# A change to a kernel

A Trainium2 kernel in raw Bass. Each change is traced through the code before it is run; then its result is given, and at the end why.

## The kernel

This version passes the check below. Parts that the changes do not touch are left out, as marked.

~~~python
from contextlib import ExitStack
import numpy as np
import concourse.bass as bass
from concourse import mybir
F32 = mybir.dt.float32
F32R = mybir.dt.float32r
I32 = mybir.dt.int32
U32 = mybir.dt.uint32
ALU = mybir.AluOpType
ACT = mybir.ActivationFunctionType
AX = mybir.AxisListType
B, F, D, N, DENSE = 512, 32, 32, 128, 16
TOP1, TOP2 = 512, 256
STACK = 64 + DENSE + 1
TOP_LOADS = 6
P = 128
BT = P // D
GB = 16
DT = P // GB
TILES = B // BT
TG = 4
GROUPS = TILES // TG
COLS = TG * P
KP = 5
SH = P // F
BANK = 512
HB = BANK // N
NK = F // HB
RING = 6
SLOTS = 3
BUFS = 3
LASTK = KP - 1
WHOLE = 1
SPLIT = KP - WHOLE
WARM_UP = 10
FIRST_ROWS = SLOTS * TG
PICKS = {"first": 0, 0: 1, 1: 2, 2: 3, 3: 4, 4: 5}
PICK_ORDER = (4, 0, 1, 2, 3)
W1_LOADS = 4
ACT_BANKS = ((0, 1, 3, 5, 6),) * TG
DVE_BANKS = tuple(tuple(k for k in range(NK) if k not in a) for a in ACT_BANKS)
FOLD = 6
HALVES = 2
def signals(banks, g, u, k):
    if k < 0:
        g, u, k = (g, u - 1, k + NK) if u else (g.plus(-1), TG - 1, k + NK)
    return g.times(sum(map(len, banks)), sum(map(len, banks[:u])) + sum(x <= k for x in banks[u]))
class Group:
    def __init__(self, i, r):
        self.i, self.r = (i if 0 <= r < SLOTS else i + r // SLOTS), r % SLOTS
    def plus(self, n):
        return Group(self.i, self.r + n)
    def times(self, k, add=0):
        return self.i * (SLOTS * k) + (self.r * k + add)
    def uses(self, k):
        return self.i * k + k
def wait(engine, semaphore, value):
    if not isinstance(value, int) or value > 0:
        engine.wait_ge(semaphore, value)
def over_groups(engine, body):
    body(Group(0, 0), 0)
    body(Group(0, 1), 1)
    loops = (GROUPS - 2) // SLOTS - 1
    with engine.Fori(0, loops) as i:
        for r in range(2, 2 + SLOTS):
            body(Group(i, r), None)
    for g in range(2 + SLOTS * loops, GROUPS):
        body(Group(g // SLOTS, g % SLOTS), g)
LAST = Group((GROUPS - 1) // SLOTS, (GROUPS - 1) % SLOTS)
def tower(nc, ids, bounds, copy_of, ones_of_b, picks, table, dense_x, dense_w, w0a, w0b, w1, wt1, wt2, bt2, wt3, y):
    ctx = ExitStack()
    with ctx:
        def sb(name, shape, dt=F32):
            return ctx.enter_context(nc.sbuf_tensor(name, shape, dt))
        def sem(name):
            return ctx.enter_context(nc.semaphore(name))
        et = nc.dram_tensor("et_scratch", [2 * F, B * D], F32, kind="Internal").ap()
# ... lines 78 to 81 left out
        rows = sb("rows", [P, TILES + TG], U32)
# ... lines 83 to 88 left out
        z_hi = sb("z_hi", [P, KP, COLS], F32R)
        z_lo = sb("z_lo", [P, KP, COLS], F32R)
# ... lines 91 to 98 left out
        prod = sb("prod", [P, BUFS, F // 2, N, 2])
        csum = sb("csum", [P, SLOTS, N, TG])
# ... lines 101 to 103 left out
        h0 = sb("h0", [P, B])
        dense_x_sb = sb("dense_x_sb", [STACK, B])
        dense_w_sb = sb("dense_w_sb", [STACK, TOP1])
        dense_x_r = sb("dense_x_r", [STACK, B], F32R)
        dense_w_r = sb("dense_w_r", [STACK, TOP1], F32R)
        h0_hi = sb("h0_hi", [P, B], F32R)
        h0_lo = sb("h0_lo", [P, B], F32R)
        h1 = sb("h1", [P, B])
        c1_end = sb("c1_end", [P, TG, N])
        wt1_sb = sb("wt1_sb", [P, 2, TOP1])
        wt1_hi = sb("wt1_hi", [P, 2, TOP1], F32R)
        wt1_lo = sb("wt1_lo", [P, 2, TOP1], F32R)
        wt2_sb = sb("wt2_sb", [P, TOP1 // P, TOP2])
        bt2_sb = sb("bt2_sb", [P, TOP2 // P])
        wt3_sb = sb("wt3_sb", [P, TOP2 // P])
        y_sb = sb("y_sb", [1, B])
        w1_raw, w0_raw = (prod[:, b, :, :, :].rearrange("p a n t -> p (a n t)").rearrange("p (h n) -> p h n", n=N)
                          for b in (2, 1))
        c_hi, c_lo = c_both[:, :, 0:COLS], c_both[:, :, COLS:2 * COLS]
        w0a_sb = w0_raw[:, 0:KP, :]
        w0b_sb = w0_raw[:, KP:2 * KP, :]
        a1_hi, a1_lo = (x[:, 0:TOP1 // P * HB, :].rearrange("p (k h) n -> p k (h n)", h=HB) for x in (w1_hi, w1_lo))
        a2 = second[:, 0:2, :]
        wt2_hi, wt2_lo = (x[:, 0:2, :].rearrange("p a (k n) -> p (a k) n", n=TOP2) for x in (z_hi, z_lo))
        h1_hi, h1_lo = z_hi[:, 3, :], z_lo[:, 3, :]
        ps_y = ctx.enter_context(nc.psum_tensor("ps_y", [P, RING, BANK], F32))
        ps_c = ctx.enter_context(nc.psum_tensor("ps_c", [P, COLS], F32))
        ps_h1 = ctx.enter_context(nc.psum_tensor("ps_h1", [P, B], F32))
        ids_in = sem("ids_in")
        w0_in = sem("w0_in")
        w1_in = [sem(f"w1_in{n}") for n in range(W1_LOADS)]
        top_in = sem("top_in")
# ... lines 136 to 156 left out
        l0_done = sem("l0_done")
# ... lines 158 to 161 left out
        h0_done = sem("h0_done")
        y_ready = sem("y_ready")
        act_scaled = sem("act_scaled")
        dve_scaled = sem("dve_scaled")
        folded = sem("folded")
# ... lines 167 to 173 left out
        stacked_rest = sem("stacked_rest")
        h1_lo_ready = sem("h1_lo_ready")
        last_h1_lo = sem("last_h1_lo")
        top_hi_ready = sem("top_hi_ready")
        top_lo_ready = sem("top_lo_ready")
        a1_hi_ready = sem("a1_hi_ready")
        a1_lo_ready = sem("a1_lo_ready")
        mm_top = sem("mm_top")
        act_top = sem("act_top")
        y_out = sem("y_out")
        block = ctx.enter_context(nc.Block())
        def buffer_of(g, u):
            return (TG * g.r + u) % BUFS
        def before(g, u, n=1):
            return (g, u - n) if u >= n else (g.plus(-1), u + TG - n)
        def bank_of(g, u, k):
            return (NK * (TG * g.r + u) + k) % RING
        free = [ps_y[:, bank_of(LAST, TG - 1, k), :] for k in range(NK - RING, NK)]
        ps_a1, ps_a2, ps_out = [ps_c[:, :]] + free[:3], free[3:5], free[5]
        early, late = slice(0, GB * (GROUPS - 1)), slice(GB * (GROUPS - 1), B)
        @block.sync
        def _(sp):
            sp.dma_start(ids_sb[:, :], ids).then_inc(ids_in, 16)
            sp.dma_start(bounds_sb[:, :], bounds).then_inc(ids_in, 16)
            def filters(n):
                fields = slice(n * F // W1_LOADS, (n + 1) * F // W1_LOADS)
                sp.dma_start(w1_raw[:, fields, :], w1[:, fields, :]).then_inc(w1_in[n], 16)
            filters(0)
            sp.dma_start(w0a_sb, w0a).then_inc(w0_in, 16)
            sp.dma_start(w0b_sb, w0b).then_inc(w0_in, 16)
            sp.dma_start(copy_sb[:, :], copy_of).then_inc(w0_in, 16)
            sp.wait_ge(picks_zeroed, 1)
            for q in range(BT):
                sp.dma_start(picks_sb[q * F:(q + 1) * F, q, :, :], picks).then_inc(picks_in, 16)
            sp.dma_start(ones_b[:, :], ones_of_b).then_inc(ones_in, 16)
            sp.wait_ge(gathered[0], 16 * TG)
            for n in range(1, W1_LOADS):
                filters(n)
            def stage(g):
                sp.dma_start(rows_now[:, g.r, :], rows[:, bass.ds(g.times(TG), TG)]).then_inc(rows_staged, 16)
            def pairs(g, following=False):
                cols = g.times(COLS)
                sp.wait_ge(gathered[g.r], g.uses(16 * TG))
                sp.sem_inc(sp_passed, 1)
                if following:
                    stage(g.plus(1))
                for copy in range(2):
                    here = et[copy * F:(copy + 1) * F, bass.ds(cols, COLS)].rearrange("f (b c) -> b f c", b=BT)
                    sp.dma_start(here, gat[:, g.r, :]).then_inc(et_written, 16)
                sp.wait_ge(et_written, g.times(32))
                sp.sem_inc(sp_passed, 1)
                wait(sp, z_ready, g.times(KP))
                sp.sem_inc(sp_passed, 1)
                row = B * D
                lead = et[0:1, bass.ds(cols, COLS)]
                def shifted(rows_on, step):
                    return bass.AP(tensor=lead.tensor, offset=lead.offset + rows_on * row,
                                   ap=[[row, F], [step, SH], [1, COLS]])
                sp.dma_start(first[:, :], shifted(0, 0)).then_inc(pairs_in[0], 16)
                for k in range(KP):
                    sp.dma_start(second[:, k, :], shifted(SH * k, row if k < LASTK else 0)).then_inc(pairs_in[k], 16)
            for g in range(1, SLOTS):
                pairs(Group(0, g))
            sp.wait_ge(rows_step, 10)
            sp.wait_ge(rows_past, 1)
            stage(Group(0, SLOTS))
            sp.dma_start(wt1_sb[:, :, :], wt1[0:2 * P, :].rearrange("(k p) n -> p k n", p=P)).then_inc(top_in, 16)
            sp.dma_start(dense_w_sb[:, :], dense_w).then_inc(top_in, 16)
            sp.dma_start(wt2_sb[:, :, :], wt2.rearrange("(k p) n -> p k n", p=P)).then_inc(top_in, 16)
            sp.dma_start(wt3_sb[:, :], wt3).then_inc(top_in, 16)
            sp.dma_start(bt2_sb[:, :], bt2).then_inc(top_in, 16)
            sp.dma_start(dense_x_sb[:, :], dense_x).then_inc(top_in, 16)
            def body(g, number):
                if number is None or number + SLOTS < GROUPS:
                    pairs(g.plus(SLOTS), number is None or number + SLOTS + 1 < GROUPS)
            over_groups(sp, body)
            sp.wait_ge(act_top, 3)
            sp.dma_start(y, y_sb[:, :]).then_inc(y_out, 16)
            sp.wait_ge(y_out, 16)
        @block.gpsimd
        def _(pool):
            def gather(g, tiles):
                if 0 in tiles:
                    pool.wait_ge(es_ready, g.times(1, 1 - SLOTS))
                    wait(pool, et_written, g.times(32, -32 * SLOTS))
                    pool.wait_ge(rows_staged, g.times(16, 16 * (1 - SLOTS)))
                    pool.sem_inc(pool_passed, 1)
                for u in tiles:
                    pool.indirect_dma_start(
                        out=gat[:, g.r, u * D:(u + 1) * D], out_offset=None, in_=table,
                        in_offset=bass.IndirectOffsetOnAxis(ap=rows_now[:, g.r, u:u + 1], axis=0),
                    ).then_inc(gathered[g.r], 16)
            def split_z(g, k):
                pool.wait_ge(z_hi_ready, g.times(SPLIT, k + 1 - WHOLE))
                wait(pool, l0_done, g.times(1))
                nc.gpsimd.tensor_tensor(z_lo[:, k, :], z[:, k, :], z_hi[:, k, :].bitcast(F32),
                                        ALU.subtract).then_inc(z_lo_ready, 1)
            def multiply(g, k):
                pool.wait_ge(pairs_in[k], g.times(32 if k == 0 else 16))
                if k < WHOLE:
                    wait(pool, l0_done, g.times(1))
                else:
                    wait(pool, z_lo_ready, g.times(SPLIT, k + 1 - KP))
                nc.gpsimd.tensor_tensor(z[:, k, :], first[:, :], second[:, k, :], ALU.mult).then_inc(z_ready, 1)
            def fold(g, u):
                last_bank = 2 * FOLD // HB - 1
                pool.wait_ge(act_scaled, signals(ACT_BANKS, g, u, last_bank))
                pool.wait_ge(dve_scaled, signals(DVE_BANKS, g, u, last_bank))
                buf = buffer_of(g, u)
                low, high = prod[:, buf, 0:FOLD // 2, :, :], prod[:, buf, FOLD // 2:FOLD, :, :]
                nc.gpsimd.tensor_tensor(high, high, low, ALU.add).then_inc(folded, 1)
            nc.gpsimd.memset(picks_sb[:, :, :, :], 0.0).then_inc(picks_zeroed, 1)
            pool.wait_ge(rows_step, 5)
            for n in range(FIRST_ROWS):
                pool.indirect_dma_start(
                    out=gat[:, n // TG, n % TG * D:(n % TG + 1) * D], out_offset=None, in_=table,
                    in_offset=bass.IndirectOffsetOnAxis(ap=rows[:, n:n + 1], axis=0),
                ).then_inc(gathered[n // TG], 16)
            Z_AT_FIRST = {0: ((1, 0), (1, 1), (1, 2)), 1: ((1, 3), (1, 4)), 3: ((2, 0),)}
            Z_LO_AT_FIRST = {1: (1,), 2: (2, 3, 4)}
            Z_AT = {0: ((1, 1), (1, 2), (1, 3)), 1: ((1, 4),), 3: ((2, 0),)}
            Z_LO_AT = {1: (1, 2), 2: (3, 4)}
            def body(g, number):
                more = number is None or number + 1 < GROUPS
                for u in range(TG):
                    products = (Z_AT_FIRST if number == 0 else Z_AT).get(u, ())
                    splits = (Z_LO_AT_FIRST if number == 0 else Z_LO_AT).get(u, ()) if more else ()
                    for n in range(max(len(products), len(splits))):
                        if n < len(products) and (number is None or number + products[n][0] < GROUPS):
                            multiply(g.plus(products[n][0]), products[n][1])
                        if n < len(splits):
                            split_z(g.plus(1), splits[n])
                    if u >= 2 and (number is None or number + SLOTS < GROUPS):
                        gather(g.plus(SLOTS), ((0,), (1, 2, 3))[u - 2])
                    fold(g, u)
                    if number == GROUPS - 1 and u < 3:
                        low, whole, high, rounded = remainders[u]
                        pool.wait_ge(top_hi_ready, rounded)
                        nc.gpsimd.tensor_tensor(low, whole, high.bitcast(F32), ALU.subtract).then_inc(top_lo_ready, 1)
            remainders = ((wt1_lo[:, :, :], wt1_sb[:, :, :], wt1_hi[:, :, :], 1), (wt2_lo, wt2_sb[:, :, :], wt2_hi, 4),
                          (h0_lo[:, :], h0[:, :], h0_hi[:, :], 5))
            over_groups(pool, body)
            pool.wait_ge(h1_ready, 1)
            pool.wait_ge(h1_hi_ready, 1)
            nc.gpsimd.tensor_tensor(h1_lo[:, early], h1[:, early], h1_hi[:, early].bitcast(F32),
                                    ALU.subtract).then_inc(h1_lo_ready, 1)
        @block.scalar
        def _(act):
            def split_z(g, k):
                act.wait_ge(z_ready, g.times(KP, k + 1))
                wait(act, l0_done, g.times(1))
                nc.scalar.activation(z_hi[:, k, :], z[:, k, :], ACT.Copy,
                                     scale=copy_sb[:, 0:1] if k == LASTK else 1.0).then_inc(z_hi_ready, 1)
            def rectify_first(tiles, hi_ready):
                act.wait_ge(l0_done, 1)
                cols = slice(tiles.start * P, tiles.stop * P)
                nc.scalar.activation(c_hi[:, 0, cols], ps_c[:, cols], ACT.Relu).then_inc(hi_ready, 1)
            def rectify_hi(g):
                act.wait_ge(l0_done, g.times(1, 1))
                if not isinstance(g.i, int) or g.i > 0:
                    act.wait_ge(h0_done, g.times(1, 1 - SLOTS))
                nc.scalar.activation(c_hi[:, g.r, :], ps_c[:, :], ACT.Relu).then_inc(c_hi_ready, 1)
            def rectify_parts(g):
                act.wait_ge(reduced, g.times(TG * HALVES, TG * HALVES))
                wait(act, c1_ready, g.times(1))
                nc.scalar.activation(c1_parts[:, :, :], csum[:, g.r, :, :], ACT.Relu).then_inc(parts_rectified, 1)
            def round_top(out, whole):
                nc.scalar.activation(out, whole, ACT.Copy).then_inc(top_hi_ready, 1)
            def rectify_end(u):
                act.wait_ge(reduced, LAST.times(TG * HALVES, (u + 1) * HALVES))
                nc.scalar.activation(c1_end[:, u, :], csum[:, LAST.r, :, u], ACT.Relu).then_inc(end_rectified, 1)
            def scale(g, u, k):
                if k == ACT_BANKS[u][0]:
                    if u == 0:
                        act.wait_ge(es_ready, g.times(1, 1))
                    wait(act, reduced, g.times(TG * HALVES, (u + 1 - BUFS) * HALVES))
                act.wait_ge(y_ready, g.times(TG * NK, u * NK + k + 1))
                for j in range(HB):
                    h = HB * k + j
                    last = nc.scalar.activation(prod[:, buffer_of(g, u), h // 2, :, h % 2],
                                                ps_y[:, bank_of(g, u, k), j * N:(j + 1) * N], ACT.Copy,
                                                scale=es[:, g.r, u, h:h + 1])
                last.then_inc(act_scaled, 1)
            def round_w1(banks):
                for k in banks:
                    act.wait_ge(w1_in[k * W1_LOADS // NK], 16)
                    nc.scalar.activation(w1_hi[:, k * HB:(k + 1) * HB, :], w1_raw[:, k * HB:(k + 1) * HB, :],
                                         ACT.Copy).then_inc(w1_hi_ready, 1)
            round_w1((0, 1))
            act.wait_ge(picked, 1)
            nc.scalar.activation(first[:, :], ps_y[:, PICKS["first"], :], ACT.Copy).then_inc(first_copied, 1)
            act.wait_ge(w0_in, 48)
            act.wait_ge(z_ready, 1)
            nc.scalar.activation(z_hi[:, LASTK, :], z[:, LASTK, :], ACT.Copy, scale=copy_sb[:, 0:1]).then_inc(z_hi_ready, SPLIT)
            round_w1((2, 3, 4, 5))
            rectify_first(slice(0, 1), first_c_hi)
            rectify_first(slice(1, TG), c_hi_ready)
            round_w1((6, 7))
            def body(g, number):
                more = number is None or number + 1 < GROUPS
                for u in range(TG):
                    for k in range(NK):
                        if number == 0 and (u, k) == (2, 0):
                            act.wait_ge(w1_lo_ready, NK)
                        if k in ACT_BANKS[u]:
                            scale(g, u, k)
                        for (n, chunk), at in (Z_HI_AT_FIRST if number == 0 else Z_HI_AT).items():
                            if at == (u, k) and (number is None or number + n < GROUPS):
                                split_z(g.plus(n), chunk)
                        if (u, k) == (1, 6) and number != 0:
                            rectify_parts(g.plus(-1))
                        if number == GROUPS - 1 and (u, k) == (0, 4):
                            act.wait_ge(top_in, TOP_LOADS * 16)
                            act.wait_ge(l0_done, GROUPS)
                            round_top(wt1_hi[:, :, :], wt1_sb[:, :, :])
                        if number == GROUPS - 1 and (u, k) == (0, 7):
                            round_top(dense_x_r[:, :], dense_x_sb[:, :])
                        if number == GROUPS - 1 and (u, k) == (1, 2):
                            round_top(dense_w_r[:, :], dense_w_sb[:, :])
                        if number == GROUPS - 1 and (u, k) == (1, 4):
                            round_top(wt2_hi, wt2_sb[:, :, :])
                        if number == GROUPS - 1 and (u, k) == (2, 1):
                            act.wait_ge(h0_done, GROUPS)
                            round_top(h0_hi[:, :], h0[:, :])
                        if number == GROUPS - 1 and (u, k) in ((2, 7), (3, 5)):
                            rectify_end(u - 2)
                        if more and (u, k) == (3, 1):
                            rectify_hi(g.plus(1))
            Z_HI_AT_FIRST = {(1, 1): (0, 5), (1, 2): (0, 7), (1, 3): (1, 1), (1, 4): (1, 5)}
            Z_HI_AT = {(1, 1): (0, 3), (1, 2): (0, 5), (1, 3): (1, 0), (1, 4): (1, 5)}
            over_groups(act, body)
            act.wait_ge(h1_done, GROUPS - 1)
            nc.scalar.activation(h1_hi[:, early], ps_h1[:, early], ACT.Copy).then_inc(h1_hi_ready, 1)
            nc.scalar.activation(h1[:, early], ps_h1[:, early], ACT.Copy).then_inc(h1_ready, 1)
            rectify_end(2)
            rectify_end(3)
            act.wait_ge(h1_done, GROUPS)
            nc.scalar.activation(h1_hi[:, late], ps_h1[:, late], ACT.Copy).then_inc(h1_hi_ready, 1)
            for j in range(TOP1 // P):
                act.wait_ge(mm_top, j + 1)
                nc.scalar.activation(a1_hi[:, j, :], ps_a1[j], ACT.Relu).then_inc(a1_hi_ready, 1)
            for j in range(TOP2 // P):
                act.wait_ge(mm_top, 5 + j)
                nc.scalar.activation(a2[:, j, :], ps_a2[j], ACT.Relu, bias=bt2_sb[:, j:j + 1]).then_inc(act_top, 1)
            act.wait_ge(mm_top, 7)
            nc.scalar.activation(y_sb[:, :], ps_out[0:1, :], ACT.Copy).then_inc(act_top, 1)
        @block.vector
        def _(dve):
            nc.vector.memset(rows[:, TILES:TILES + TG], 0).then_inc(rows_past, 1)
            dve.wait_ge(ids_in, 32)
            for part, at in ((slice(0, FIRST_ROWS), 0), (slice(FIRST_ROWS, TILES), 5)):
                nc.vector.tensor_copy(idf[:, part], ids_sb[:, part]).then_inc(rows_step, 1)
                dve.wait_ge(rows_step, at + 1)
                nc.vector.tensor_scalar(neg[:, part], idf[:, part], 0.0, bounds_sb[:, 1:2], ALU.is_lt,
                                        ALU.mult).then_inc(rows_step, 1)
                dve.wait_ge(rows_step, at + 2)
                nc.vector.tensor_tensor(idf[:, part], idf[:, part], neg[:, part], ALU.add).then_inc(rows_step, 1)
                dve.wait_ge(rows_step, at + 3)
                nc.vector.tensor_scalar(neg[:, part], idf[:, part], 0.0, bounds_sb[:, 0:1], ALU.max,
                                        ALU.min).then_inc(rows_step, 1)
                dve.wait_ge(rows_step, at + 4)
                nc.vector.tensor_scalar(rows[:, part], neg[:, part], bounds_sb[:, 2:3], None, ALU.add).then_inc(rows_step, 1)
            dve.wait_ge(w0_in, 48)
            nc.vector.tensor_tensor(w0_sum[:, :, :], w0a_sb, w0b_sb, ALU.add).then_inc(w0_step, 1)
            dve.wait_ge(w0_step, 1)
            nc.vector.tensor_copy(w0_hi[:, :, :], w0_sum[:, :, :]).then_inc(w0_step, 1)
            dve.wait_ge(w0_step, 2)
            nc.vector.tensor_tensor(w0_lo[:, 0:LASTK, :], w0_sum[:, 0:LASTK, :], w0_hi[:, 0:LASTK, :].bitcast(F32),
                                    ALU.subtract).then_inc(w_ready, 1)
            nc.vector.scalar_tensor_tensor(out=w0_lo[:, LASTK, :], in0=w0_hi[:, LASTK, :].bitcast(F32), scalar=copy_sb[:, 1:2],
                                           in1=w0_sum[:, LASTK, :], op0=ALU.mult, op1=ALU.add).then_inc(w_ready, 1)
            def turn(g):
                dve.wait_ge(gathered[g.r], g.uses(16 * TG))
                nc.vector.transpose(es[:, g.r, :, :], gat[:, g.r, :].rearrange("p (u o d) -> p o u d", u=TG, d=DT)).then_inc(es_ready, 1)
            def multiply_picked(k, place):
                dve.wait_ge(picked, place)
                nc.vector.tensor_tensor(z[:, k, :], first[:, :], ps_y[:, PICKS[k], :], ALU.mult).then_inc(z_ready, 1)
            def rest_first(tiles, lo_ready):
                dve.wait_ge(first_c_hi, 1)
                dve.wait_ge(c_hi_ready, 1)
                cols = slice(tiles.start * P, tiles.stop * P)
                nc.vector.scalar_tensor_tensor(out=c_lo[:, 0, cols], in0=ps_c[:, cols], scalar=0.0,
                                               in1=c_hi[:, 0, cols].bitcast(F32),
                                               op0=ALU.max, op1=ALU.subtract).then_inc(lo_ready, 1)
            def rest_c(g):
                dve.wait_ge(c_hi_ready, g.times(1, 1))
                nc.vector.scalar_tensor_tensor(out=c_lo[:, g.r, :], in0=ps_c[:, :], scalar=0.0, in1=c_hi[:, g.r, :].bitcast(F32),
                                               op0=ALU.max, op1=ALU.subtract).then_inc(c_lo_ready, 1)
            def sum_h0(g):
                dve.wait_ge(c_lo_ready, g.times(1, 1))
                nc.vector.tensor_reduce(
                    h0[:, bass.ds(g.times(GB), GB)],
                    c_both[:, g.r, :].bitcast(F32).rearrange("p (o b d) -> p b o d", b=GB, d=DT),
                    AX.XY, ALU.add).then_inc(h0_done, 1)
            def scale(g, u, k):
                if k == DVE_BANKS[u][0]:
                    if u == 0:
                        dve.wait_ge(es_ready, g.times(1, 1))
                    wait(dve, reduced, g.times(TG * HALVES, (u + 1 - BUFS) * HALVES))
                dve.wait_ge(y_ready, g.times(TG * NK, u * NK + k + 1))
                fields = slice(HB * k, HB * (k + 1))
                pairs = slice(HB // 2 * k, HB // 2 * (k + 1))
                nc.vector.tensor_tensor(
                    prod[:, buffer_of(g, u), pairs, :, :],
                    ps_y[:, bank_of(g, u, k), :].rearrange("p (a n t) -> p a n t", n=N, t=2),
                    es[:, g.r, u, fields].rearrange("p (a t) -> p a t", t=2).unsqueeze(2).to_broadcast([P, HB // 2, N, 2]),
                    ALU.mult).then_inc(dve_scaled, 1)
            def reduce(g, u, half):
                if half == 0:
                    dve.wait_ge(folded, g.times(TG, u + 1))
                    dve.wait_ge(act_scaled, signals(ACT_BANKS, g, u, NK - 1))
                    dve.wait_ge(dve_scaled, signals(DVE_BANKS, g, u, NK - 1))
                maps = slice(half * N // HALVES, (half + 1) * N // HALVES)
                nc.vector.tensor_reduce(csum[:, g.r, maps, u], prod[:, buffer_of(g, u), FOLD // 2:F // 2, maps, :].rearrange("p a n t -> p n a t"),
                                        AX.XY, ALU.add).then_inc(reduced, 1)
            def add_parts(g):
                dve.wait_ge(parts_rectified, g.times(1, 1))
                nc.vector.tensor_reduce(c1[:, g.r, :], c1_parts[:, :, :], AX.X, ALU.add).then_inc(c1_ready, 1)
            def rest_w1(k):
                dve.wait_ge(w1_hi_ready, k + 1)
                part = slice(k * HB, (k + 1) * HB)
                nc.vector.tensor_tensor(w1_lo[:, part, :], w1_raw[:, part, :],
                                        w1_hi[:, part, :].bitcast(F32), ALU.subtract).then_inc(w1_lo_ready, 1)
            rest_w1(0)
            rest_w1(1)
            dve.wait_ge(first_copied, 1)
            for place, k in enumerate(PICK_ORDER):
                multiply_picked(k, place + 2)
                if place in (2, 3):
                    rest_w1(place)
            dve.wait_ge(z_hi_ready, SPLIT)
            nc.vector.tensor_tensor(z_lo[:, LASTK, :], z[:, LASTK, :], z_hi[:, LASTK, :].bitcast(F32),
                                    ALU.subtract).then_inc(z_lo_ready, SPLIT)
            turn(Group(0, 0))
            rest_w1(4)
            rest_w1(5)
            rest_first(slice(0, 1), first_c_lo)
            rest_first(slice(1, TG), c_lo_ready)
            def stack_rest(rounded, whole, at, rows):
                dve.wait_ge(top_hi_ready, at)
                nc.vector.tensor_tensor(rounded[rows, :], whole[rows, :], rounded[rows, :].bitcast(F32),
                                        ALU.subtract).then_inc(stacked_rest, 1)
            def body(g, number):
                more = number is None or number + 1 < GROUPS
                for u in range(TG):
                    for k in range(NK):
                        if number == 0 and u == 0 and k in (0, 3):
                            rest_w1({0: 6, 3: 7}[k])
                        if k in DVE_BANKS[u]:
                            scale(g, u, k)
                        if number == 0 and (u, k) == (1, 2):
                            sum_h0(g)
                        closing = number == GROUPS - 1 and u == 3
                        if k == 2 and closing:
                            reduce(g, 2, 0)
                        elif k == 2 and not (number == 0 and u < 2):
                            reduce(*before(g, u, 2), 1)
                        if (u, k) == (2, 4) and number != 0:
                            add_parts(g.plus(-1))
                        if k == 6 and closing:
                            reduce(g, 2, 1)
                        elif k == 6 and not (number == 0 and u == 0):
                            reduce(*before(g, u), 0)
                        if number == GROUPS - 1 and (u, k) == (2, 7):
                            reduce(g, 1, 1)
                        if number != 0 and (u, k) == (0, 4):
                            sum_h0(g)
                        if number == GROUPS - 1 and (u, k) == (1, 3):
                            stack_rest(dense_x_r, dense_x_sb, 2, slice(32, 32 + DENSE))
                        if number == GROUPS - 1 and (u, k) == (2, 3):
                            stack_rest(dense_w_r, dense_w_sb, 3, slice(64, STACK))
                        if more and (u, k) == (2, 3):
                            turn(g.plus(1))
                        if more and (u, k) == (3, 3):
                            rest_c(g.plus(1))
            over_groups(dve, body)
            for half in range(HALVES):
                reduce(LAST, TG - 1, half)
            dve.wait_ge(h1_hi_ready, 2)
            nc.vector.tensor_tensor(h1_lo[:, late], ps_h1[:, late], h1_hi[:, late].bitcast(F32),
                                    ALU.subtract).then_inc(last_h1_lo, 1)
            for j in range(TOP1 // P):
                dve.wait_ge(a1_hi_ready, j + 1)
                nc.vector.scalar_tensor_tensor(out=a1_lo[:, j, :], in0=ps_a1[j], scalar=0.0, in1=a1_hi[:, j, :].bitcast(F32),
                                               op0=ALU.max, op1=ALU.subtract).then_inc(a1_lo_ready, 1)
        @block.tensor
        def _(pe):
            def layer0(g, k, number=None):
                if k == 0:
                    wait(pe, c_lo_ready, g.times(1))
                if k < WHOLE or (number == 0 and k < LASTK):
                    if number == 0:
                        pe.wait_ge(z_ready, PICK_ORDER.index(k) + 1)
                    else:
                        pe.wait_ge(z_ready, g.times(KP, k + 1))
                    nc.tensor.matmul(ps_c[:, :], w0_sum[:, k, :], z[:, k, :].rearrange("p (b o d) -> p o b d", b=GB, d=DT),
                                     start=(k == 0), stop=False)
                    return
                pe.wait_ge(z_lo_ready, g.times(SPLIT, k + 1 - WHOLE))
                high, low = (x[:, k, :].rearrange("p (b o d) -> p o b d", b=GB, d=DT) for x in (z_hi, z_lo))
                if k == LASTK:
                    nc.tensor.matmul(ps_c[:, :], w0_lo[:, k, :], low, start=False, stop=True).then_inc(l0_done, 1)
                    return
                nc.tensor.matmul(ps_c[:, :], w0_hi[:, k, :], high, start=(k == 0), stop=False)
                nc.tensor.matmul(ps_c[:, :], w0_lo[:, k, :], high, start=False, stop=False)
                nc.tensor.matmul(ps_c[:, :], w0_hi[:, k, :], low, start=False, stop=False)
            def layer1(g, u, k, number, parts=("hi", "lo")):
                if number is None or number > 0 or NK * u + k >= RING:
                    wait(pe, act_scaled, signals(ACT_BANKS, g, u, k - RING))
                    wait(pe, dve_scaled, signals(DVE_BANKS, g, u, k - RING))
                if number == 0 and u == 0:
                    pe.wait_ge(w1_lo_ready, k + 1)
                out = ps_y[:, bank_of(g, u, k), :]
                hi, lo = (x[:, g.r, u * P:(u + 1) * P] for x in (c_hi, c_lo))
                w_hi, w_lo = (x[:, k * HB:(k + 1) * HB, :].rearrange("p h n -> p (h n)") for x in (w1_hi, w1_lo))
                if "hi" in parts:
                    nc.tensor.matmul(out, hi, w_hi, start=True, stop=False)
                    nc.tensor.matmul(out, hi, w_lo, start=False, stop=False)
                if "lo" not in parts:
                    return
                if number == 0 and u == 0 and k == 0:
                    pe.wait_ge(first_c_lo, 1)
                elif k == 0 and u == (1 if number == 0 else 0):
                    pe.wait_ge(c_lo_ready, g.times(1, 1))
                nc.tensor.matmul(out, lo, w_hi, start=False, stop=True).then_inc(y_ready, 1)
            def sum_h1(g):
                pe.wait_ge(c1_ready, g.times(1, 1))
                nc.tensor.matmul(ps_h1[:, bass.ds(g.times(GB), GB)], c1[:, g.r, :], ones_b[:, :],
                                 start=True, stop=True).then_inc(h1_done, 1)
# ... lines 603 to 617 left out
            Z_USED_AT_FIRST = ((1, 1), (1, 6), (2, 2), (2, 5), (2, 7))
            Z_USED_AT = ((0, 6), (1, 6), (2, 1), (2, 4), (2, 6))
            def body(g, number):
                more = number is None or number + 1 < GROUPS
                z_used_at = Z_USED_AT_FIRST if number == 0 else Z_USED_AT
                for u in range(TG):
                    if number == 0 and u == 0:
                        pe.wait_ge(first_c_hi, 1)
                    elif u == (1 if number == 0 else 0):
                        pe.wait_ge(c_hi_ready, g.times(1, 1))
                    for k in range(NK):
                        if number == 0 and u == 0 and k < 2:
                            layer1(g, u, k, number, ("hi",))
                            if k == 1:
                                layer1(g, u, 0, number, ("lo",))
                                layer1(g, u, 1, number, ("lo",))
                        else:
                            layer1(g, u, k, number)
                        if more and (u, k) in z_used_at:
                            layer0(g.plus(1), z_used_at.index((u, k)))
                        if (u, k) == (3, 3) and number != 0:
                            sum_h1(g.plus(-1))
                        if number == GROUPS - 1 and (u, k) == (3, 5):
                            pe.wait_ge(c_lo_ready, GROUPS)
                            pe.wait_ge(top_lo_ready, 3)
                            pe.wait_ge(stacked_rest, 2)
                            top_start(0)
            def top_start(j):
                cols = slice(j * P, (j + 1) * P)
                nc.tensor.matmul(ps_a1[j], dense_w_r[:, cols], dense_x_r[:, :], start=True, stop=False)
                nc.tensor.matmul(ps_a1[j], wt1_hi[:, 0, cols], h0_hi[:, :], start=False, stop=False)
                nc.tensor.matmul(ps_a1[j], wt1_lo[:, 0, cols], h0_hi[:, :], start=False, stop=False)
                nc.tensor.matmul(ps_a1[j], wt1_hi[:, 0, cols], h0_lo[:, :], start=False, stop=False)
            def add_h1(j, columns, weights, values, stop):
                return nc.tensor.matmul(ps_a1[j][:, columns], weights[:, 1, j * P:(j + 1) * P], values[:, columns],
                                        start=False, stop=stop)
            def sum_end(u):
                pe.wait_ge(end_rectified, u + 1)
                return nc.tensor.matmul(ps_h1[:, late], c1_end[:, u, :], ones_b[:, :], start=(u == 0), stop=(u == TG - 1))
            over_groups(pe, body)
            for j in range(1, TOP1 // P):
                pe.wait_ge(act_scaled, signals(ACT_BANKS, LAST, TG - 1, NK - RING + j - 1))
                pe.wait_ge(dve_scaled, signals(DVE_BANKS, LAST, TG - 1, NK - RING + j - 1))
                top_start(j)
            pe.wait_ge(h1_hi_ready, 1)
            for j in range(TOP1 // P):
                add_h1(j, early, wt1_hi, h1_hi, False)
                add_h1(j, early, wt1_lo, h1_hi, False)
            pe.wait_ge(h1_lo_ready, 1)
            for j in range(TOP1 // P):
# ... lines 668 to 677 left out
            for j in range(TOP1 // P):
                add_h1(j, late, wt1_hi, h1_lo, True).then_inc(mm_top, 1)
            pe.wait_ge(act_scaled, signals(ACT_BANKS, LAST, TG - 1, NK - 1))
            pe.wait_ge(dve_scaled, signals(DVE_BANKS, LAST, TG - 1, NK - 1))
            for k in range(TOP1 // P):
                pe.wait_ge(a1_hi_ready, k + 1)
# ... lines 684 to 688 left out
                for j in range(TOP2 // P):
                    last = nc.tensor.matmul(ps_a2[j], wt2_hi[:, k, j * P:(j + 1) * P], a1_lo[:, k, :],
                                            start=False, stop=(k == TOP1 // P - 1))
                    if k == TOP1 // P - 1:
                        last.then_inc(mm_top, 1)
            for k in range(TOP2 // P):
                pe.wait_ge(act_top, k + 1)
                last = nc.tensor.matmul(ps_out[0:1, :], wt3_sb[:, k:k + 1], a2[:, k, :],
                                        start=(k == 0), stop=(k == TOP2 // P - 1))
            last.then_inc(mm_top, 1)
def filters_by_bank(w1):
    w = w1.reshape(NK, HB, N, N).transpose(2, 0, 1, 3)
    out = np.empty((N, NK, HB * N), w1.dtype)
    for k in range(NK):
        bank = w[:, k]
        if k in DVE_BANKS[0]:
            bank = bank.reshape(N, HB // 2, 2, N).transpose(0, 1, 3, 2)
        out[:, k] = bank.reshape(N, HB * N)
    return out.reshape(N, F, N)
def row_picks():
    step, same = (np.zeros((F, P + P // 2), np.float32) for _ in range(2))
    for p in range(P + P // 2):
        step[(p // SH + p % SH) % F, p] = 1
        same[p // SH % F, p] = 1
    return np.stack([step, same], 1)
# ... lines 714 to 728 left out
def stacked(rows, last):
    out = np.zeros((STACK, rows.shape[1]), np.float32)
    for at in (0, 32, 64):
        out[at:at + DENSE] = rows
    for at in (0, 64):
        out[at + DENSE] = last
    return out
def kernel(**inputs):
# ... lines 737 to 744 left out
    arrays = {
        "ids": np.ascontiguousarray(x["ids"].reshape(GROUPS, BT, TG, F).transpose(1, 3, 0, 2).reshape(P, TILES)),
        "bounds": np.tile(np.stack([counts - 1, counts, bases], 1).astype(np.float32), (BT, 1)),
        "copy_of": np.tile(np.array([[0, 0], [1, 0], [0, -1], [0, 0]], np.float32), (F, 1)),
# ... lines 749 to 762 left out
    args = [nc.dram_tensor(n, a.shape, mybir.dt.from_np(a.dtype), kind="ExternalInput").ap() for n, a in arrays.items()]
    y = nc.dram_tensor("y", (1, B), F32, kind="ExternalOutput").ap()
# ... lines 765 to 768 left out
~~~

## The check

Each version is built for the chip and then run in the instruction-level simulator with its race detector on. The run must end, and the outputs must be finite and agree with the reference within bounds. A version can fail by a data race, a semaphore race, a deadlock, NaN or inf, wrong values, a read of memory that it has not written, or a refusal by the build. The simulator fills memory that was never written with NaN and refuses most reads of bytes that still belong to an earlier tile.

## Change 1, to the kernel above

~~~diff
--- before.py
+++ after.py
@@ -40,6 +40,7 @@
 ACT_BANKS = ((0, 1, 3, 5, 6),) * TG
 DVE_BANKS = tuple(tuple(k for k in range(NK) if k not in a) for a in ACT_BANKS)
 FOLD = 6
+FOLD_LAST = (10, 10, 10, 8)
 HALVES = 2
 def signals(banks, g, u, k):
     if k < 0:
@@ -113,6 +114,8 @@
         wt1_sb = sb("wt1_sb", [P, 2, TOP1])
         wt1_hi = sb("wt1_hi", [P, 2, TOP1], F32R)
         wt1_lo = sb("wt1_lo", [P, 2, TOP1], F32R)
+        wt2_hi = sb("wt2_hi", [P, TOP1 // P, TOP2], F32R)
+        wt2_lo = sb("wt2_lo", [P, TOP1 // P, TOP2], F32R)
         wt2_sb = sb("wt2_sb", [P, TOP1 // P, TOP2])
         bt2_sb = sb("bt2_sb", [P, TOP2 // P])
         wt3_sb = sb("wt3_sb", [P, TOP2 // P])
@@ -124,7 +127,6 @@
         w0b_sb = w0_raw[:, KP:2 * KP, :]
         a1_hi, a1_lo = (x[:, 0:TOP1 // P * HB, :].rearrange("p (k h) n -> p k (h n)", h=HB) for x in (w1_hi, w1_lo))
         a2 = second[:, 0:2, :]
-        wt2_hi, wt2_lo = (x[:, 0:2, :].rearrange("p a (k n) -> p (a k) n", n=TOP2) for x in (z_hi, z_lo))
         h1_hi, h1_lo = z_hi[:, 3, :], z_lo[:, 3, :]
         ps_y = ctx.enter_context(nc.psum_tensor("ps_y", [P, RING, BANK], F32))
         ps_c = ctx.enter_context(nc.psum_tensor("ps_c", [P, COLS], F32))
@@ -180,12 +182,15 @@
         a1_lo_ready = sem("a1_lo_ready")
         mm_top = sem("mm_top")
         act_top = sem("act_top")
+        dve_top = sem("dve_top")
         y_out = sem("y_out")
         block = ctx.enter_context(nc.Block())
         def buffer_of(g, u):
             return (TG * g.r + u) % BUFS
         def before(g, u, n=1):
             return (g, u - n) if u >= n else (g.plus(-1), u + TG - n)
+        def fields_folded(g, u):
+            return FOLD_LAST[u] if isinstance(g.i, int) and g.times(1) == GROUPS - 1 else FOLD
         def bank_of(g, u, k):
             return (NK * (TG * g.r + u) + k) % RING
         free = [ps_y[:, bank_of(LAST, TG - 1, k), :] for k in range(NK - RING, NK)]
@@ -247,7 +252,7 @@
                 if number is None or number + SLOTS < GROUPS:
                     pairs(g.plus(SLOTS), number is None or number + SLOTS + 1 < GROUPS)
             over_groups(sp, body)
-            sp.wait_ge(act_top, 3)
+            sp.wait_ge(act_top, 2)
             sp.dma_start(y, y_sb[:, :]).then_inc(y_out, 16)
             sp.wait_ge(y_out, 16)
         @block.gpsimd
@@ -276,12 +281,16 @@
                     wait(pool, z_lo_ready, g.times(SPLIT, k + 1 - KP))
                 nc.gpsimd.tensor_tensor(z[:, k, :], first[:, :], second[:, k, :], ALU.mult).then_inc(z_ready, 1)
             def fold(g, u):
-                last_bank = 2 * FOLD // HB - 1
+                count = fields_folded(g, u)
+                last_bank = (2 * count - 1) // HB
                 pool.wait_ge(act_scaled, signals(ACT_BANKS, g, u, last_bank))
                 pool.wait_ge(dve_scaled, signals(DVE_BANKS, g, u, last_bank))
                 buf = buffer_of(g, u)
-                low, high = prod[:, buf, 0:FOLD // 2, :, :], prod[:, buf, FOLD // 2:FOLD, :, :]
+                low, high = prod[:, buf, 0:count // 2, :, :], prod[:, buf, count // 2:count, :, :]
                 nc.gpsimd.tensor_tensor(high, high, low, ALU.add).then_inc(folded, 1)
+            def stack_rest(rounded, whole, at):
+                nc.gpsimd.tensor_tensor(rounded[at, :], whole[at, :], rounded[at, :].bitcast(F32),
+                                        ALU.subtract).then_inc(stacked_rest, 1)
             nc.gpsimd.memset(picks_sb[:, :, :, :], 0.0).then_inc(picks_zeroed, 1)
             pool.wait_ge(rows_step, 5)
             for n in range(FIRST_ROWS):
@@ -306,12 +315,35 @@
                     if u >= 2 and (number is None or number + SLOTS < GROUPS):
                         gather(g.plus(SLOTS), ((0,), (1, 2, 3))[u - 2])
                     fold(g, u)
-                    if number == GROUPS - 1 and u < 3:
-                        low, whole, high, rounded = remainders[u]
-                        pool.wait_ge(top_hi_ready, rounded)
-                        nc.gpsimd.tensor_tensor(low, whole, high.bitcast(F32), ALU.subtract).then_inc(top_lo_ready, 1)
-            remainders = ((wt1_lo[:, :, :], wt1_sb[:, :, :], wt1_hi[:, :, :], 1), (wt2_lo, wt2_sb[:, :, :], wt2_hi, 4),
-                          (h0_lo[:, :], h0[:, :], h0_hi[:, :], 5))
+                    if (number, u) == (GROUPS - 3, 2):
+                        pool.wait_ge(top_in, TOP_LOADS * 16)
+                        nc.gpsimd.tensor_copy(wt1_hi[:, :, :], wt1_sb[:, :, :]).then_inc(top_hi_ready, 1)
+                    if (number, u) == (GROUPS - 3, 3):
+                        pool.wait_ge(top_hi_ready, 1)
+                        nc.gpsimd.tensor_tensor(wt1_lo[:, :, :], wt1_sb[:, :, :], wt1_hi[:, :, :].bitcast(F32),
+                                                ALU.subtract).then_inc(top_lo_ready, 1)
+                    if (number, u) == (GROUPS - 2, 1):
+                        nc.gpsimd.tensor_copy(wt2_hi[:, :, :], wt2_sb[:, :, :]).then_inc(top_hi_ready, 1)
+                    if (number, u) == (GROUPS - 2, 2):
+                        pool.wait_ge(top_hi_ready, 2)
+                        nc.gpsimd.tensor_tensor(wt2_lo[:, :, :], wt2_sb[:, :, :], wt2_hi[:, :, :].bitcast(F32),
+                                                ALU.subtract).then_inc(top_lo_ready, 1)
+                    if (number, u) == (GROUPS - 2, 3):
+                        nc.gpsimd.tensor_copy(dense_x_r[:, :], dense_x_sb[:, :]).then_inc(top_hi_ready, 1)
+                        nc.gpsimd.tensor_copy(dense_w_r[:, :], dense_w_sb[:, :]).then_inc(top_hi_ready, 1)
+                    if (number, u) == (GROUPS - 1, 0):
+                        pool.wait_ge(top_hi_ready, 4)
+                        pool.wait_ge(folded, LAST.times(TG, 1))
+                        stack_rest(dense_x_r, dense_x_sb, slice(32, 32 + DENSE))
+                        pool.wait_ge(stacked_rest, 1)
+                        stack_rest(dense_w_r, dense_w_sb, slice(64, STACK))
+                        pool.wait_ge(stacked_rest, 2)
+                    if (number, u) == (GROUPS - 1, 1):
+                        pool.wait_ge(h0_done, GROUPS)
+                        nc.gpsimd.tensor_copy(h0_hi[:, :], h0[:, :]).then_inc(top_hi_ready, 1)
+                        pool.wait_ge(top_hi_ready, 5)
+                        nc.gpsimd.tensor_tensor(h0_lo[:, :], h0[:, :], h0_hi[:, :].bitcast(F32),
+                                                ALU.subtract).then_inc(top_lo_ready, 1)
             over_groups(pool, body)
             pool.wait_ge(h1_ready, 1)
             pool.wait_ge(h1_hi_ready, 1)
@@ -337,8 +369,6 @@
                 act.wait_ge(reduced, g.times(TG * HALVES, TG * HALVES))
                 wait(act, c1_ready, g.times(1))
                 nc.scalar.activation(c1_parts[:, :, :], csum[:, g.r, :, :], ACT.Relu).then_inc(parts_rectified, 1)
-            def round_top(out, whole):
-                nc.scalar.activation(out, whole, ACT.Copy).then_inc(top_hi_ready, 1)
             def rectify_end(u):
                 act.wait_ge(reduced, LAST.times(TG * HALVES, (u + 1) * HALVES))
                 nc.scalar.activation(c1_end[:, u, :], csum[:, LAST.r, :, u], ACT.Relu).then_inc(end_rectified, 1)
@@ -382,19 +412,6 @@
                                 split_z(g.plus(n), chunk)
                         if (u, k) == (1, 6) and number != 0:
                             rectify_parts(g.plus(-1))
-                        if number == GROUPS - 1 and (u, k) == (0, 4):
-                            act.wait_ge(top_in, TOP_LOADS * 16)
-                            act.wait_ge(l0_done, GROUPS)
-                            round_top(wt1_hi[:, :, :], wt1_sb[:, :, :])
-                        if number == GROUPS - 1 and (u, k) == (0, 7):
-                            round_top(dense_x_r[:, :], dense_x_sb[:, :])
-                        if number == GROUPS - 1 and (u, k) == (1, 2):
-                            round_top(dense_w_r[:, :], dense_w_sb[:, :])
-                        if number == GROUPS - 1 and (u, k) == (1, 4):
-                            round_top(wt2_hi, wt2_sb[:, :, :])
-                        if number == GROUPS - 1 and (u, k) == (2, 1):
-                            act.wait_ge(h0_done, GROUPS)
-                            round_top(h0_hi[:, :], h0[:, :])
                         if number == GROUPS - 1 and (u, k) in ((2, 7), (3, 5)):
                             rectify_end(u - 2)
                         if more and (u, k) == (3, 1):
@@ -412,9 +429,8 @@
             for j in range(TOP1 // P):
                 act.wait_ge(mm_top, j + 1)
                 nc.scalar.activation(a1_hi[:, j, :], ps_a1[j], ACT.Relu).then_inc(a1_hi_ready, 1)
-            for j in range(TOP2 // P):
-                act.wait_ge(mm_top, 5 + j)
-                nc.scalar.activation(a2[:, j, :], ps_a2[j], ACT.Relu, bias=bt2_sb[:, j:j + 1]).then_inc(act_top, 1)
+            act.wait_ge(mm_top, 5)
+            nc.scalar.activation(a2[:, 0, :], ps_a2[0], ACT.Relu, bias=bt2_sb[:, 0:1]).then_inc(act_top, 1)
             act.wait_ge(mm_top, 7)
             nc.scalar.activation(y_sb[:, :], ps_out[0:1, :], ACT.Copy).then_inc(act_top, 1)
         @block.vector
@@ -484,7 +500,7 @@
                     dve.wait_ge(act_scaled, signals(ACT_BANKS, g, u, NK - 1))
                     dve.wait_ge(dve_scaled, signals(DVE_BANKS, g, u, NK - 1))
                 maps = slice(half * N // HALVES, (half + 1) * N // HALVES)
-                nc.vector.tensor_reduce(csum[:, g.r, maps, u], prod[:, buffer_of(g, u), FOLD // 2:F // 2, maps, :].rearrange("p a n t -> p n a t"),
+                nc.vector.tensor_reduce(csum[:, g.r, maps, u], prod[:, buffer_of(g, u), fields_folded(g, u) // 2:F // 2, maps, :].rearrange("p a n t -> p n a t"),
                                         AX.XY, ALU.add).then_inc(reduced, 1)
             def add_parts(g):
                 dve.wait_ge(parts_rectified, g.times(1, 1))
@@ -509,10 +525,6 @@
             rest_w1(5)
             rest_first(slice(0, 1), first_c_lo)
             rest_first(slice(1, TG), c_lo_ready)
-            def stack_rest(rounded, whole, at, rows):
-                dve.wait_ge(top_hi_ready, at)
-                nc.vector.tensor_tensor(rounded[rows, :], whole[rows, :], rounded[rows, :].bitcast(F32),
-                                        ALU.subtract).then_inc(stacked_rest, 1)
             def body(g, number):
                 more = number is None or number + 1 < GROUPS
                 for u in range(TG):
@@ -538,10 +550,6 @@
                             reduce(g, 1, 1)
                         if number != 0 and (u, k) == (0, 4):
                             sum_h0(g)
-                        if number == GROUPS - 1 and (u, k) == (1, 3):
-                            stack_rest(dense_x_r, dense_x_sb, 2, slice(32, 32 + DENSE))
-                        if number == GROUPS - 1 and (u, k) == (2, 3):
-                            stack_rest(dense_w_r, dense_w_sb, 3, slice(64, STACK))
                         if more and (u, k) == (2, 3):
                             turn(g.plus(1))
                         if more and (u, k) == (3, 3):
@@ -556,6 +564,8 @@
                 dve.wait_ge(a1_hi_ready, j + 1)
                 nc.vector.scalar_tensor_tensor(out=a1_lo[:, j, :], in0=ps_a1[j], scalar=0.0, in1=a1_hi[:, j, :].bitcast(F32),
                                                op0=ALU.max, op1=ALU.subtract).then_inc(a1_lo_ready, 1)
+            dve.wait_ge(mm_top, 6)
+            nc.vector.tensor_scalar(a2[:, 1, :], ps_a2[1], bt2_sb[:, 1:2], 0.0, ALU.add, ALU.max).then_inc(dve_top, 1)
         @block.tensor
         def _(pe):
             def layer0(g, k, number=None):
@@ -626,6 +636,8 @@
                     elif u == (1 if number == 0 else 0):
                         pe.wait_ge(c_hi_ready, g.times(1, 1))
                     for k in range(NK):
+                        if number == GROUPS - 1 and u == 3 and k in (6, 7):
+                            top_start(k - 5)
                         if number == 0 and u == 0 and k < 2:
                             layer1(g, u, k, number, ("hi",))
                             if k == 1:
@@ -637,12 +649,15 @@
                             layer0(g.plus(1), z_used_at.index((u, k)))
                         if (u, k) == (3, 3) and number != 0:
                             sum_h1(g.plus(-1))
-                        if number == GROUPS - 1 and (u, k) == (3, 5):
+                        if number == GROUPS - 1 and (u, k) == (3, 1):
                             pe.wait_ge(c_lo_ready, GROUPS)
                             pe.wait_ge(top_lo_ready, 3)
                             pe.wait_ge(stacked_rest, 2)
                             top_start(0)
             def top_start(j):
+                if j > 0:
+                    pe.wait_ge(act_scaled, signals(ACT_BANKS, LAST, TG - 1, NK - RING + j - 1))
+                    pe.wait_ge(dve_scaled, signals(DVE_BANKS, LAST, TG - 1, NK - RING + j - 1))
                 cols = slice(j * P, (j + 1) * P)
                 nc.tensor.matmul(ps_a1[j], dense_w_r[:, cols], dense_x_r[:, :], start=True, stop=False)
                 nc.tensor.matmul(ps_a1[j], wt1_hi[:, 0, cols], h0_hi[:, :], start=False, stop=False)
@@ -655,10 +670,7 @@
                 pe.wait_ge(end_rectified, u + 1)
                 return nc.tensor.matmul(ps_h1[:, late], c1_end[:, u, :], ones_b[:, :], start=(u == 0), stop=(u == TG - 1))
             over_groups(pe, body)
-            for j in range(1, TOP1 // P):
-                pe.wait_ge(act_scaled, signals(ACT_BANKS, LAST, TG - 1, NK - RING + j - 1))
-                pe.wait_ge(dve_scaled, signals(DVE_BANKS, LAST, TG - 1, NK - RING + j - 1))
-                top_start(j)
+            top_start(3)
             pe.wait_ge(h1_hi_ready, 1)
             for j in range(TOP1 // P):
                 add_h1(j, early, wt1_hi, h1_hi, False)
@@ -692,7 +704,7 @@
                     if k == TOP1 // P - 1:
                         last.then_inc(mm_top, 1)
             for k in range(TOP2 // P):
-                pe.wait_ge(act_top, k + 1)
+                pe.wait_ge(*((act_top, 1), (dve_top, 1))[k])
                 last = nc.tensor.matmul(ps_out[0:1, :], wt3_sb[:, k:k + 1], a2[:, k, :],
                                         start=(k == 0), stop=(k == TOP2 // P - 1))
             last.then_inc(mm_top, 1)
~~~

### Trace

1. The hunks, in order.
 - `FOLD_LAST` is new.
 - `wt2_hi`/`wt2_lo` become their own SBUF tensors, [128, 4, 256] F32R, in place of views of `z_hi`/`z_lo`.
 - `dve_top` and `fields_folded` are new. SP waits `act_top` 2, not 3.
 - `fold` takes a per-tile count.
 - The pool engine takes over the rounding of wt1, wt2, dense x/w and h0, and the remainders of dense x/w. ACT and DVE lose theirs.
 - `a2[:, 1]` moves to DVE.
 - `reduce` starts at `fields_folded // 2`.
 - `top_start(0)` moves to (3,1), and 1 and 2 move into the body before k = 6 and 7, with their waits inside.
 - PE waits `act_top` 1, then `dve_top` 1.

2. Group numbers. TILES = 128 and GROUPS = 32. `loops` = 30 // 3 - 1 = 9, so the Fori covers groups 2 to 28 and 29, 30, 31 are unrolled with a number. `GROUPS - 3` = 29 is therefore seen by `(number, u) == (GROUPS - 3, 2)`. LAST is Group(10, 1). `fields_folded` needs an int `i` and 3*10+1 = 31. Inside the Fori `g.i` is no int, so FOLD = 6. At group 31, `before(g, 0, 2)` gives Group(10, 0), which is 30, so 6 again: fold and reduce agree on every tile.

3. Fold arithmetic. `prod` dimension 2 holds 16 field pairs. Count 6: last bank (12-1)//4 = 2, as before. Count 10: low pairs 0:5, high 5:10, fields 0..19, last bank 19//4 = 4; reduce covers 5:16. Count 8: last bank 3, reduce covers 4:16. No pair is lost or counted twice. Could DVE or ACT write bank 5 and later during the fold? Those are pairs 10 and up, disjoint from 0:10. Buffer reuse by tile u=3 waits `reduced` at 248+2, which follows `folded` of u=0.

4. The pool chain through `top_hi_ready`. wt1 copy makes 1, and wt1_lo waits 1; wt2 copy 2, wt2_lo waits 2; dense x and w 3 and 4, and `stack_rest` waits 4; h0 makes 5, waited. Every increment is now on one engine and each value needs all increments issued so far. The Trainium skill's GPSIMD page asks for a wait where a Pool instruction reads partitions that a different core wrote in the preceding Pool instruction; here each dependent pair has one. `LAST.times(TG, 1)` = 120 + 5 = 125 = 31*4+1, the fold just issued, so that wait is satisfiable. `stacked_rest` is waited at 1, then 2.

5. Do the top weights exist? SP issues six loads on `top_in`: wt1, dense_w, wt2, wt3, bt2, dense_x. 6*16 = 96 = `TOP_LOADS * 16`, so the pool wait means all landed. ACT lost its own `top_in` wait and reads `bt2_sb`; DVE newly reads `bt2_sb[:, 1:2]`; PE reads `wt3_sb`. Pool waits `top_in`, then raises `top_lo_ready`; PE waits 3 of it before `top_start(0)`; `mm_top` comes later. ACT waits `mm_top` 5 and DVE 6, so all are ordered transitively.

6. Removed wait `l0_done, GROUPS` on ACT guarded writing wt2 over `z_hi`. That alias is gone. `h1_hi` still sits in `z_hi[:, 3]`. It is written after `h1_done` 31, from `sum_h1(30)` at PE (3,3) of group 31, behind all layer 0 matmuls; besides, ACT's `rectify_hi(31)` waits `l0_done` 32. The pool's read of `z_hi` precedes `z_lo_ready`, which PE awaited. `h1_lo` is written after `h1_hi_ready`. Ordered.

7. PSUM. `ps_c` is reused by `top_start(0)` after `c_lo_ready` 32, which follows `c_hi_ready`, so both readers are done. `free[0..2]` are the banks of k = 2, 3, 4 in tile (31, 3). With RING 6, k=6 takes the bank of k=0 and k=7 that of k=1, so those three get no later layer 1 write. `top_start(1)` waits scaling through k = 8-6+0 = 2; `top_start(2)` k = 3; `top_start(3)` k = 4. Eight banks total, each output of `ps_a1`, `ps_a2` and `ps_out` its own, so no `start` of one clears another's bits.

8. Cycles? PE before (3,6) waits for DVE scaling (3,2). That needs `y_ready` of (3,2), already issued, and reduce(0, half 1), done by DVE at (2,2) after fold 0. `top_start(2)` needs ACT (3,3), behind rectify_end(0) at (2,7), which needs that same reduce. PE at (3,1) needs `top_lo_ready` 3 from pool after fold(31,1), which needs only tile 1 scaling and `h0_done` 32; DVE gives the latter at (0,4), with c_lo(31) made in group 30. Pool's `top_in` wait at group 29 depends only on early SP loads. DVE reduce(1,0) at (2,6) needs fold 1, placed ahead of the h0 work. No loop.

9. The ending. `mm_top`: four from add_h1, 5 and 6 from the ps_a2 groups, 7 last. ACT reads `ps_a2[0]` after 5 while PE may write `ps_a2[1]`: different banks. DVE reads `ps_a2[1]` after 6. `act_top` reaches 2 only with `y_sb` written, since ACT does a2 first; SP's 2 is right. max(x + b, 0) equals the biased Relu. One fp32 PSUM input, a [P,1] scalar and an SBUF output are legal on VectorE. `a2[:, 1]` overlays `second[:, 1]`, whose last reader, pool, lies before the layer 0 matmuls.

10. Operands on GpSimd: all SBUF. `tensor_copy` F32 to F32R is new there, though subtractions already write F32R on that engine. Whether its rounding matches ACT's the Trainium skill does not say; `lo` is computed from the stored `hi`, so the split stays consistent for any rounding. `stack_rest` starts at partitions 32 and 64, and sources and output share the start.

11. Space: growth 2*4096 = 8192 bytes per partition. Declarations for several tensors are left out (lines 78-103), so their shapes are inferred from use. z, z_hi, z_lo, second: 40960; first 2048; prod 49152; csum 6144; c1 and parts 3584; nine 2048-byte top tensors 18432; wt1 trio 12288; wt2_sb 4096; y_sb 2048; w1 pair 32768; c_both 12288; gat and es 3072; w0 trio 7680; picks 4*2*192*4 = 6144; small ones about 2212. Sum 202916, with growth 211108, against about 208 KiB. About 1.8 KB remains, enough for small padding; the estimate is tight.

12. Weighing. No ordering fault or miscount appears. The riskiest new access is PE's early write into `free[0]` inside group 31, closed by `pe.wait_ge(act_scaled, signals(ACT_BANKS, LAST, TG - 1, NK - RING + j - 1))` and its DVE twin. What doubt remains is the SBUF total, resting on unseen shapes, and the GpSimd copy into F32R. The forecast is a pass.

Verdict before the run: it passes the check (chance of passing: 83 in 100).

### Result

The version passed the check. It also gave the right result on a Trainium2 chip.

## Why change 1 passed

A near version failed with a data race:

~~~text
RaceCondition: Serialization hazard (Pool instruction with Q7 core 2 reading SBUF partitions 32-47 then Pool instruction with Q7 core 0 reading SBUF partitions 32-47): the earlier instruction is Pool instruction #544 and engine Pool is only synchronized with Pool instructions through #543 when the current instruction issues; two Q7 cores both reading, or both writing, the same 16 SBUF partitions at the same time can corrupt data and hang the Pool engine (seen on trn2 hardware). Make the Pool engine wait for the earlier instruction's completion before it issues the current one.
Earlier instruction:
[cut]
~~~

From that version to this one:

~~~diff
--- before.py
+++ after.py
@@ -334,6 +334,9 @@
                     if (number, u) == (GROUPS - 1, 0):
                         pool.wait_ge(top_hi_ready, 4)
+                        pool.wait_ge(folded, LAST.times(TG, 1))
                         stack_rest(dense_x_r, dense_x_sb, slice(32, 32 + DENSE))
+                        pool.wait_ge(stacked_rest, 1)
                         stack_rest(dense_w_r, dense_w_sb, slice(64, STACK))
+                        pool.wait_ge(stacked_rest, 2)
                     if (number, u) == (GROUPS - 1, 1):
                         pool.wait_ge(h0_done, GROUPS)
~~~

The fragile place is the moved `stack_rest`, now on Pool. Its operands begin at partition 32, then 64. In a Pool instruction the Q7 cores are counted from the operand's start partition (a settled fact; the message agrees). So in the first call core 0 reads partitions 32-47. The instruction just before it, `fold(g, u)` for group 31, tile 0, spans 128 partitions from 0, so core 2 reads 32-47 there. `pool.wait_ge(top_hi_ready, 4)` covers the four copies but not that fold.

`pool.wait_ge(folded, LAST.times(TG, 1))` does: 10*12 + 5 = 125 = 31*4 + 1, the increment of that fold. The near version lacks it, and its message has exactly this shape: core 2, then core 0, on 32-47, Pool synchronized only through the instruction before. The cut message does not name the pair, but the code fixes it: only the first `stack_rest` puts core 0 on 32-47, and the only Pool instruction issued after the copies that `top_hi_ready` 4 covers is this fold, so #544 is the fold.

`pool.wait_ge(stacked_rest, 2)` guards the next fold the same way: its cores 2, 4 and 5 own 32-47, 64-79 and 80, which core 0 or 1 served in the two calls. No run of a version lacking only that line is shown. `pool.wait_ge(stacked_rest, 1)` parts calls on 32-47 and 64-80, which share no partition. In the earlier kernel these subtractions ran on DVE.

The trace in hindsight. Right outcome, but no step decided the case. Step 4 computed 125 correctly and called the wait "satisfiable" without asking what it protects; it tested only "dependent" pairs, while the fold and `stack_rest` share no data, only partitions served by different cores. Step 10 saw the starts 32 and 64 and noted only that sources and output share them, not which Q7 cores then serve those partitions. Step 12 named the PSUM write into `free[0]` as riskiest; the near run points to the Pool pair.

Step 8 is false in "needs only tile 1 scaling and `h0_done` 32": Pool must also pass fold(31,0) and the waits `folded` 125, `stacked_rest` 1 and 2, and `top_hi_ready` 4 and 5. No cycle follows from these.

The pass settles that the tensors of step 11 fit, an estimate that rested on left-out shapes, and that the F32R copy of step 10 is accepted.

To carry over. When work on a partition slice that starts above 0 moves to Pool, count the Q7 cores from that start and check that Pool waits for each neighbouring Pool instruction in which another core reads the same 16 partitions that the moved work reads, or writes the same 16 that it writes, even when no data passes between them.
